# A change to a kernel

A Trainium2 kernel in raw Bass. Each change is traced through the code before it is run; then its result is given, and at the end why.

## The kernel

This version passes the check below. Parts that the changes do not touch are left out, as marked.

~~~python
from contextlib import ExitStack
import concourse.bass as bass
from concourse import mybir
ALU = mybir.AluOpType
ACT = mybir.ActivationFunctionType
AX = mybir.AxisListType
F32 = mybir.dt.float32
F32R = mybir.dt.float32r
I32 = mybir.dt.int32
U32 = mybir.dt.uint32
P = 128
B, S, D = 4, 256, 256
T = B * S
KC = D // P
NT = T // P
H, HD, TAPS = 16, 128, 4
# ... lines 17 to 20 left out
UPC = KC * INTER
LUTC = 2 * UPC + MT * D
LW = LUTC // H
LTURN = LUT // 2
# ... lines 25 to 30 stand in the diff
assert LW * H == LUTC and HD == P
C_ID, C_ONE, C_INV, C_STRICT, C_MASK, C_SEAM, C_COS, C_SIN, C_IOTA, C_TOK = 0, 128, 256, 384, 512, 640, 643, 899, 1155, 1187
C_SEL = 1195
# ... lines 34 to 43 stand in the diff
    def norm(tag, step, k=KC - 1):
        order = [t for t in ("n0", "r0", "n1", "n2", "n3", "n4")
                 if t not in {"mean": "r0 n4", "centred": "r0 n4", "scaled": "r0 n4", "out": "r0 n4", "sq": "r0", "var": "r0", "rows": "r0", "rows_sb": "r0"}
                 .get(step, "").split()]
# ... lines 48 to 53 stand in the diff
        with nc.sbuf_tensor(name, [P, cols], F32) as t:
            plain = t[:, :]
        return plain, sb(name + "_r", cols, F32R)
    with ctx:
        psum = ctx.enter_context(nc.psum_tensor("psum", [P, 8 * 512], F32))[:, :]
        def bank(i, n=512):
            return psum[:, i * 512:i * 512 + n]
# ... lines 61 to 66 stand in the diff
        iota_e, tok_id = cst[:, C_IOTA:C_IOTA + E], cst[:, C_TOK:C_TOK + NT]
        small = sb("small", 680)
        used = [0]
        def few(n):
            v = small[:, used[0]:used[0] + n]
            used[0] += n
            assert used[0] <= 640
            return v
        mod = [few(6 * KC * B), few(6 * KC * B)]
        msgn, mabs = few(6 * KC * B), few(6 * KC * B)
        stat, rstd, neg_half = few(NT), few(NT), few(2 * NT)
        ct = [few(KC * B), few(KC * B)]
        a_tok, a_head = few(H * NT), few(NT)
        ssq_s, rqk0, rqk1 = few(2 * NT), few(2 * NT), few(2 * NT)
        rqk = [rqk0, rqk1]
# ... lines 82 to 88 stand in the diff
        def carve(*sizes, base=0, of=arena):
            o, v = base, []
            for n in sizes:
                v.append(of[:, o:o + n])
                o += n
            assert o <= ARENA, o
            return v
# ... lines 96 to 108 left out
        ln_c, ln_sq, ln_b, rb, gsb, hsb0, hsb1, post_idx, post_tmp = carve(KC * T, KC * T, T, T, T, T, T, LPOST, 4 * LPOST)
# ... lines 110 to 115 left out
        pt_h, pt_l = carve(4 * 512, 4 * 512, base=11 * T, of=arena_r)
        code, scl, w10, w11 = carve(QKV, QKV, QKV, QKV, base=15 * T)
        wqh0, wqh1, wql0, wql1 = carve(QK, QK, QK, QK, base=15 * T + 4 * QKV, of=arena_r)
        (wo_c,) = carve(H * D, base=15 * T + 4 * QKV + 4 * QK)
        (wo_s,) = carve(H * D, base=9 * T)
# ... lines 121 to 136 stand in the diff
            return v.rearrange("p (b s) -> p b s", b=B)
        def by_tile(v, n=P):
            return v.rearrange("p (i t) -> p i t", t=n)
        def over_cols(v, n):
            return v.unsqueeze(2).broadcast_to([P, v.shape[1], n])
        def over_tiles(v, n):
            return v.unsqueeze(1).broadcast_to([P, n, v.shape[1]])
# ... lines 144 to 148 left out
        def mean_pe(pe, tag, changed=None):
# ... lines 150 to 155 left out
            i.then_inc(norm(tag, "mean")[0], 1)
        def select(i):
            return cst[:, C_SEL + 2 * NT - 1 - i:C_SEL + 4 * NT - 1 - i]
        def var_pe(pe, tag):
            for k in range(KC):
                pe.wait_ge(*norm(tag, "sq", k))
# ... lines 162 to 164 left out
            i.then_inc(norm(tag, "rows")[0], 1)
            pe.wait_ge(*norm(tag, "rows_sb"))
            nc.tensor.transpose(bank(3)[:, 0:2 * NT], ln_b[0:2 * NT, 0:P], ident[0:2 * NT, 0:2 * NT])\
                .then_inc(norm(tag, "var")[0], 1)
# ... lines 169 to 225 left out
        def slot(i):
            return psum[:, i * T:i * T + T]
# ... lines 228 to 246 left out
        def since(h, n):
            return not isinstance(h, int) or h >= n
# ... lines 249 to 251 left out
        def _(sp):
# ... lines 253 to 259 left out
            sp.dma_start(lut, a["lut"].broadcast_to([P, LUT])).then_inc(sg("in_lut"), 16)
            sp.dma_start(pre_idx.bitcast(I32), a["idx_pre"]).then_inc(sg("in_idx"), 16)
# ... lines 262 to 267 left out
            def lut_out(h, hh):
                sp.wait_ge(sg("a0_lut_add"), LTURN * (h + 1))
                sp.dma_start(lut_w[:, bass.ds(LPRE + hh * LW, LW)], lacc).then_inc(sg("a0_lut_out"), 16)
            def turn(h, hh, par, ahead):
                if since(h, 1):
                    sp.wait_ge(sg("a0_gm"), h)
                sp.dma_start(gate[:, 0:T], b_rows[bass.ds(h, 1), :].broadcast_to([P, T])).then_inc(sg("a0_b"), 16)
# ... lines 275 to 280 left out
                if ahead:
                    sp.wait_ge(sg("a0_z"), h + 1)
                    sp.dma_start(wh[par], a["w_qkvz"][h + 2]).then_inc(sg(f"a0_w{par}"), 16)
                if par == 1:
                    lut_out(h, hh)
# ... lines 286 to 291 stand in the diff
                turn(2 * i, i, 0, True)
                turn(2 * i + 1, i, 1, True)
            turn(H - 2, H // 2 - 1, 0, False)
            turn(H - 1, H // 2 - 1, 1, False)
            sp.wait_ge(sg("a0_z"), H)
            sp.wait_ge(sg("a0_lut_out"), 16 * (H // 2))
            sp.dma_start(wout, a["w_out"]).then_inc(sg("in_wout"), 16)
            sp.wait_ge(sg("a0_gT_sb"), H)
            sp.dma_start(post_idx.bitcast(I32), a["idx_post"]).then_inc(sg("in_idx"), 16)
            sp.wait_ge(sg("lut_post_dve"), LUT - 1)
            sp.wait_ge(sg("lut_post_pool"), LUT - 1)
            sp.wait_ge(sg("attn_out"), KC)
# ... lines 304 to 310 left out
            for g in range(4):
                sp.dma_start(wo_s[32 * g:32 * g + 32, :], a["wo_scales"][g:g + 1, :].broadcast_to([32, H * D]))\
                    .then_inc(sg("in_wo"), 16)
# ... lines 314 to 351 stand in the diff
            sp.wait_ge(sg("out_written"), 16 * KC)
        @block.tensor
        def _(pe):
# ... lines 355 to 370 left out
            def by_halves(dst, w_h, w_l, x_h, x_l, start, stop):
                nc.tensor.matmul(dst, w_l, x_h, start=start, stop=False, skip_group_check=True)
                nc.tensor.matmul(dst, w_h, x_l, start=False, stop=False, skip_group_check=True)
                return nc.tensor.matmul(dst, w_h, x_h, start=False, stop=stop, skip_group_check=True)
            pe.wait_ge(*norm("n0", "out"))
# ... lines 376 to 393 left out
            def turn(h, hh, par, st):
# ... lines 395 to 459 left out
                if 2 in st:
# ... lines 461 to 463 left out
                    for i in range(NT):
                        o = slot(1)[:, i * P:i * P + P]
                        m = nc.tensor.matmul(o, A[:, i * P:i * P + P], v_tok[:, i * P:i * P + P], start=True, stop=(i % 2 == 0),
                                             skip_group_check=True)
# ... lines 468 to 588 left out
            pe.wait_ge(sg("in_lo"), KC)
# ... lines 590 to 596 left out
            pe.wait_ge(sg("xr"), 1)
            for t in range(NT):
                for k in range(KC):
# ... lines 600 to 660 stand in the diff
            for l in range(2):
                nc.scalar.activation(ct[l], ct[l], ACT.Silu).then_inc(sg("silu_c"), 1)
            square_act(act, "n0", ln_c, ("n0", "centred"))
            act.wait_ge(sg("ba_ps"), 1)
            nc.scalar.activation(ba_sb, psum[0:2 * H, 4 * 512:4 * 512 + T], ACT.Copy).then_inc(sg("ba_sb"), 1)
            def turn(h, hh, par, st):
                def cw(w, j):
                    return par_in[:, bass.ds(M_CW + (w * H + h) * TAPS + j, 1)]
                def silu_and_tap(w, s, dst):
# ... lines 670 to 672 left out
                    nc.scalar.activation(by_batch(u[s])[:, :, PAD:PAD + S], by_batch(slot({"q": 0, "k": 1, "v": 0}[s])),
                                         ACT.Silu).then_inc(sg("a0_silu_" + s), 1)
                    act.wait_ge(sg("a0_silu_" + s), h + 1)
                    if s == "v":
                        if since(h, 2):
                            act.wait_ge(sg("a0_vT"), h - 1)
                    elif since(h, 1):
                        act.wait_ge(sg("a0_sw_" + s), 32 * h)
                        act.wait_ge(sg("a0_rc_" + s), h)
                        act.wait_ge(sg("a0_sq_" + s), h)
                    nc.scalar.activation(by_batch(dst), by_batch(u[s])[:, :, 0:S], ACT.Copy, scale=cw(w, 0))\
# ... lines 684 to 690 stand in the diff
                    act.wait_ge(sg("a0_gT"), h - 1)
                    nc.scalar.activation(G[:, bass.ds((h - 2) * T, T)], psum[:, 4 * 512:4 * 512 + T], ACT.Copy,
                                         scale=par_in[:, bass.ds(M_NW + h - 2, 1)]).then_inc(sg("a0_gT_sb"), 1)
                if 1 in st:
# ... lines 695 to 701 left out
                    act.wait_ge(sg("a0_z"), h + 1)
                    if since(h, 2):
                        act.wait_ge(sg("a0_gT"), h - 1)
                    nc.scalar.activation(sz[par], slot(1), ACT.Silu).then_inc(sg("a0_silu_z"), 1)
                    act.wait_ge(sg("a0_ab"), h + 1)
                    nc.scalar.activation(gate, gate, ACT.Tanh, scale=0.5).then_inc(sg("a0_tanh"), 1)
                if 2 in st:
                    act.wait_ge(sg("a0_vT"), h)
                    if since(h, 2):
                        act.wait_ge(sg("a0_o"), h - 1)
                    act.wait_ge(sg("a0_rqk"), h)
# ... lines 713 to 716 left out
                    m.then_inc(sg("a0_v_tok"), 1)
                    act.wait_ge(sg("a0_o"), h)
                    if since(h, 2):
                        act.wait_ge(sg("a0_sqo"), h - 1)
# ... lines 721 to 738 left out
            def turn1(h, hh, par, st):
# ... lines 740 to 752 left out
                def pt_upper(b):
                    act.wait_ge(sg("a1_T"), 4 * (h - 1) + b + 1)
                    nc.scalar.activation(pt_h[:, b * 512:b * 512 + 512], bank(6 + b % 2), ACT.Copy).then_inc(sg("a1_pt_hi"), 1)
                if 1 in st:
                    act.wait_ge(sg("a1_wmul"), h + 1)
                    nc.scalar.activation(w1_h[par], w1[par][:, 0:QK], ACT.Copy).then_inc(sg("a1_w_hi"), 1)
# ... lines 759 to 777 left out
                if 1 in st:
                    act.wait_ge(sg("a1_v"), h + 1)
                    nc.scalar.activation(v_h[par], slot(0), ACT.Copy).then_inc(sg("a1_hi"), 1)
            for k in range(KC):
                act.wait_ge(*norm("n2", "out", k))
                nc.scalar.activation(chunk(hh_h, k), chunk(h_t, k), ACT.Copy).then_inc(sg("in_hi"), 1)
# ... lines 784 to 825 stand in the diff
                dve.wait_ge(sg("mod_ps"), l + 1)
                n = KC * B
                done = sg("mod")
                nc.vector.tensor_copy(mod[l], bank(6 + l)[:, 0:6 * n]).then_inc(done, 1)
                dve.wait_ge(done, 4 * l + 1)
# ... lines 831 to 836 left out
                i.then_inc(done, 1)
                dve.wait_ge(done, 4 * l + 2)
# ... lines 839 to 841 left out
                i.then_inc(done, 1)
                dve.wait_ge(done, 4 * l + 3)
# ... lines 844 to 846 left out
                i.then_inc(done, 1)
                dve.wait_ge(done, 4 * l + 4)
# ... lines 849 to 910 left out
                    nc.vector.tensor_tensor(A, psum[:, 4 * 512:4 * 512 + BAND], gm, ALU.mult).then_inc(sg("a0_A"), 1)
# ... lines 912 to 973 left out
            def turn1(h, hh, par, st):
# ... lines 975 to 991 left out
                def lower(n, dst, src, upper, bias=None):
                    dve.wait_ge(sg("a1_hi"), 3 * h + n)
                    if bias is None:
                        m = nc.vector.tensor_tensor(dst, src, upper.bitcast(F32), ALU.subtract)
                    else:
                        m = nc.vector.scalar_tensor_tensor(dst, src, par_in[:, bass.ds(M_BQKV + bias, 1)], upper.bitcast(F32),
                                                           ALU.add, ALU.subtract)
                    m.then_inc(sg("a1_lo"), 1)
# ... lines 1000 to 1025 left out
                if 2 in st:
                    dve.wait_ge(sg("a1_o"), h)
                    nc.vector.tensor_scalar(G[:, bass.ds((h - 1) * T, T)], slot(1), par_in[:, bass.ds(M_BQKV + 2 * H + h - 1, 1)],
                                            None, ALU.add).then_inc(sg("a1_o_sb"), 1)
            turns1(dve, turn1)
            for k in range(KC):
                dve.wait_ge(sg("attn_out"), KC + k + 1)
# ... lines 1033 to 1040 left out
            dve.wait_ge(*norm("n4", "spread"))
            for k in range(KC):
                i = nc.vector.scalar_tensor_tensor(chunk(xr, k), chunk(h_t, k), par_in[:, M_RMS + k:M_RMS + k + 1],
                                                   psum[:, 4 * 512:4 * 512 + T], ALU.mult, ALU.mult)
            i.then_inc(sg("xr"), 1)
            link, step = sg("moe_link"), [0]
            def done(ins):
# ... lines 1048 to 1060 stand in the diff
            for t in range(NT):
                i = nc.vector.max(m8[:, t * 8:t * 8 + 8], ex[:, t * E:t * E + E])
            done(i)
            for t in range(NT):
# ... lines 1065 to 1124 stand in the diff
                pool.wait_ge(sg("lut_tmp"), j + 1)
                if j > 1:
                    pool.wait_ge(sg("lut_pre"), j - 1)
                nc.gpsimd.tensor_tensor(lut_w[:, 0:LPRE], pre_tmp[:, 0:LPRE] if j == 1 else lut_w[:, 0:LPRE],
                                        pre_tmp[:, j * LPRE:j * LPRE + LPRE], ALU.add).then_inc(sg("lut_pre"), 1)
            pool.wait_ge(*norm("n0", "out"))
# ... lines 1131 to 1133 left out
            i.then_inc(sg("pool_set"), 1)
            pool.wait_ge(sg("a_sb"), 1)
            pool.wait_ge(sg("in_cst"), 16)
            def turn(h, hh, par, st):
# ... lines 1138 to 1141 left out
                def add(js):
                    for j in js:
# ... lines 1144 to 1146 left out
                        if j == 1 and par == 0:
                            if since(h, 1):
                                pool.wait_ge(sg("a0_lut_out"), 16 * hh)
                            nc.gpsimd.tensor_tensor(lacc, lt[0], lt[1], ALU.add).then_inc(sg("a0_lut_add"), 2)
                        else:
                            pool.wait_ge(sg("a0_lut_add"), LTURN * h + j)
                            nc.gpsimd.tensor_tensor(lacc, lacc, lt[j], ALU.add).then_inc(sg("a0_lut_add"), 1)
                if 1 in st:
                    nc.gpsimd.tensor_copy(a_head, a_tok[:, bass.ds(h * NT, NT)]).then_inc(sg("a0_a"), 1)
# ... lines 1156 to 1161 left out
                    nc.gpsimd.tensor_tensor(blocks(gate), blocks(gate), over_cols(a_head, P), ALU.mult).then_inc(sg("a0_ab"), 1)
# ... lines 1163 to 1167 left out
                    nc.gpsimd.tensor_tensor(rqk[1 - par], ssq_s, neg_half, ALU.pow).then_inc(sg("a0_rqk"), 1)
                if 1 in st:
                    for j, s in enumerate("qk"):
                        pool.wait_ge(sg("a0_conv_" + s), 3 * h + 3)
                        if since(h, 1):
                            pool.wait_ge(sg("a0_S"), h)
# ... lines 1174 to 1185 left out
            def weights(h, par):
# ... lines 1187 to 1189 left out
                nc.gpsimd.tensor_tensor(w1[par], code, scl, ALU.mult).then_inc(sg("a1_wmul"), 1)
# ... lines 1191 to 1196 left out
            nc.gpsimd.tensor_tensor(wo_c, wo_c, wo_s, ALU.mult).then_inc(sg("a1_womul"), 1)
            rstd_pool(pool, "n2")
            weights_lower(0, 0)
            weights(1, 1)
            weights_lower(1, 1)
            with pool.Fori(1, H // 2) as i:
                for par in range(2):
# ... lines 1204 to 1241 stand in the diff
    from concourse.bass_utils import run_bass_kernel_spmd as _run
    x = {k: np.asarray(v) for k, v in inputs.items()}
    def rows(w):
        return np.ascontiguousarray(w.reshape(-1, P, w.shape[1]).transpose(1, 0, 2)).reshape(P, -1)
# ... lines 1246 to 1299 left out
    code_rows = nc.dram_tensor("code_rows", (NE, T), F32, kind="Internal").ap()
# ... lines 1301 to 1304 left out
~~~

## The check

Each version is built for the chip and then run in the instruction-level simulator with its race detector on. The run must end, and the outputs must be finite and agree with the reference within bounds. A version can fail by a data race, a semaphore race, a deadlock, NaN or inf, wrong values, a read of memory that it has not written, or a refusal by the build. The simulator fills memory that was never written with NaN and refuses most reads of bytes that still belong to an earlier tile.

## Change 1, to the kernel above

~~~diff
--- before.py
+++ after.py
@@ -25,6 +25,11 @@
 LPRE, LPOST = 2 * LW, 6 * LW
 E, TOPK, CAP = 32, 4, 256
 NE = E + 1
+ROW = D + E
+SLOTS = E * CAP
+NOWHERE = 1 << 20
+RING, WRING = 6, 4
+HALF = CAP // 2
 QKV = 3 * KC * P
 EW = 3 * D
 SCALE = float(HD) ** -0.5
@@ -34,10 +39,18 @@
 C_ALL = C_SEL + 4 * NT - 1
 M_CW, M_NW, M_WBA, M_BQKV, M_BO, M_RMS, M_GW = 0, 192, 208, 272, 320, 322, 324
 M_ALL = 324 + KC * E
+REUSED = {"moe_T": "a0_q", "moe_xT_0": "a0_k", "moe_xT_1": "a0_v", "moe_up_0": "a0_z", "moe_up_1": "a0_S", "moe_act": "a0_A",
+          "moe_silu": "a0_o", "moe_eo_0": "a0_g", "moe_eo_1": "a0_gT", "moe_down": "a0_vT", "moe_xt": "a0_v_tok",
+          "moe_sh_up": "a0_tanh", "moe_mask": "a0_gm", "moe_count": "a0_rqk", "moe_sum": "a0_ab", "moe_xt_ps": "a0_gT_sb",
+          "moe_sh_down": "a0_sqo", "moe_y0": "a0_silu_q", "moe_wov": "a0_silu_k", "moe_slot": "a0_silu_v",
+          "moe_dst": "a0_silu_z"}
 def build(nc, a, out, b_rows, code_rows):
     ctx = ExitStack()
+    slot_rows = nc.dram_tensor("slot_rows", (SLOTS, ROW), F32, kind="Internal").ap()
+    out_rows = nc.dram_tensor("out_rows", (T * TOPK, D), F32, kind="Internal").ap()
     named = {}
     def sg(name):
+        name = REUSED.get(name, name)
         if name not in named:
             named[name] = ctx.enter_context(nc.semaphore(name))
         return named[name]
@@ -48,6 +61,12 @@
         if step in ("centred", "sq", "scaled", "out"):
             return sg("norm_" + step), order.index(tag) * KC + k + 1
         return sg("norm_" + step), order.index(tag) + 1
+    def at(name, n):
+        return sg(name), n + (H if name in REUSED else 0)
+    def rows_back(t):
+        if t < RING:
+            return sg(f"moe_xb{t}"), 16 * (-(-(E - t) // RING) + 1)
+        return sg(f"moe_w{t - RING}"), 16 * (E // WRING + 1)
     def sb(name, cols, dt=F32):
         return ctx.enter_context(nc.sbuf_tensor(name, [P, cols], dt))[:, :]
     def twice(name, cols):
@@ -61,6 +80,7 @@
         x_t, h_t = sb("x_t", KC * T), sb("h_t", KC * T)
         cst, par_in = sb("cst", C_ALL), sb("par_in", M_ALL)
         lut_w, lut_w_r = twice("lut_w", LUTC)
+        nowhere, nil = sb("nowhere", ROW), sb("nil", D)
         ident, ones, inv_d = cst[:, C_ID:C_ID + P], cst[:, C_ONE:C_ONE + P], cst[:, C_INV:C_INV + P]
         strict, mask, seam = cst[:, C_STRICT:C_STRICT + P], cst[:, C_MASK:C_MASK + P], cst[:, C_SEAM:C_SEAM + PAD]
         cos_t, sin_t = cst[:, C_COS:C_COS + S], cst[:, C_SIN:C_SIN + S]
@@ -82,7 +102,7 @@
         ss_all = few(H * NT)
         nmax, rsum, rinv = few(8), few(8), few(8)
         lut = few(LUT)
-        a_star = few(2)
+        tok4 = few(NT)
         ARENA = 25408
         arena, arena_r = twice("arena", ARENA)
         G, halves = twice("G", H * T)
@@ -121,16 +141,23 @@
         hh_h, hh_l = lut_w_r[:, 0:KC * T], lut_w_r[:, KC * T:2 * KC * T]
         q_h, q_l, v_h, v_l = [qh0, qh1], [ql0, ql1], [vh0, vh1], [vl0, vl1]
         prob, w1, w1_h, w1_l = [p0, p1], [w10, w11], [wqh0, wqh1], [wql0, wql1]
-        (xr, we0, we1, cb0, cb1, sg0, sg1, aa0, aa1, ov, code_t, oh, lg, ex, mk, eqs, pos, tot, m8, mi, mif) = carve(
-            KC * T, EW, EW, T, T, T, T, T, T, T, T, NT * E, NT * E, NT * E, NT * E, NT * E, NT * E, NT * E,
-            NT * 8, NT * 8, NT * 8, base=5 * T)
-        we, code_b, sgl, aa = [we0, we1], [cb0, cb1], [sg0, sg1], [aa0, aa1]
-        xr_h, xr_l = halves[:, 0:KC * T], halves[:, KC * T:2 * KC * T]
-        aa_h = [halves[:, (2 * KC + i) * T:(2 * KC + i + 1) * T] for i in range(2)]
-        aa_l = [halves[:, (2 * KC + 2 + i) * T:(2 * KC + 3 + i) * T] for i in range(2)]
-        eh = [halves[:, (2 * KC + 4) * T + i * EW:(2 * KC + 4) * T + i * EW + EW] for i in range(2)]
-        el = [halves[:, (2 * KC + 4) * T + (2 + i) * EW:(2 * KC + 4) * T + (3 + i) * EW] for i in range(2)]
-        t_star = small[0:1, 640:640 + NE].bitcast(I32)
+        (xr, we0, we1, we2, we3) = carve(KC * T, EW, EW, EW, EW, base=5 * T)
+        we = [we0, we1, we2, we3]
+        moe_tiles = carve(*[2 * ROW] * RING, *[2 * CAP] * 2, *[CAP] * 4, *[2 * D] * RING, T, D, base=10 * T)
+        xb, moe_tiles = moe_tiles[:RING], moe_tiles[RING:]
+        xT, sgl, aa, eo = moe_tiles[0:2], moe_tiles[2:4], moe_tiles[4:6], moe_tiles[6:6 + RING]
+        wov_t, over = moe_tiles[6 + RING:]
+        (eqall, prod, lg, ex, mk, rank, val, far, m8, mi, mif, slot_f, slot_i, w4, mx, sm) = carve(
+            TOPK * NT * E, TOPK * NT * E, *[NT * E] * 6, NT * 8, NT * 8, NT * 8, NT * TOPK, NT * TOPK, NT * TOPK, NT, NT,
+            base=10 * T + RING * 2 * ROW + 4 * CAP + 4 * CAP + RING * 2 * D + T + D)
+        def carve_g(o, *sizes):
+            v = []
+            for n in sizes:
+                v.append(G[:, o:o + n])
+                o += n
+            assert o <= H * T
+            return v
+        wsh, sgs, aas, y0, xt, o4 = carve_g(0, EW, T, T, KC * T, NT * ROW, NT * TOPK * D)
         def chunk(t, k):
             return t[:, k * T:(k + 1) * T]
         def by_batch(v):
@@ -286,6 +313,11 @@
                     if ahead:
                         sp.wait_ge(sg("a0_lut_tmp"), LTURN * (h + 1))
                         sp.dma_start(lidx_i, a["idx"][hh + 1]).then_inc(sg("a0_idx"), 16)
+                sp.dma_start(slot_rows.rearrange("(h p r) c -> h p r c", h=H, p=P)[h],
+                             nowhere.unsqueeze(1).broadcast_to([P, SLOTS // (H * P), ROW])).then_inc(sg("moe_fill"), 16)
+                sp.dma_start(out_rows.rearrange("(h p r) c -> h p r c", h=H, p=P)[h],
+                             nil.unsqueeze(1).broadcast_to([P, T * TOPK // (H * P), D])).then_inc(sg("moe_fill"), 16)
+            sp.wait_ge(sg("pool_fill"), 1)
             turn(0, 0, 0, True)
             turn(1, 0, 1, True)
             with sp.Fori(1, H // 2 - 1) as i:
@@ -314,38 +346,34 @@
             with sp.Fori(1, H) as h:
                 sp.wait_ge(sg("a1_wmul"), h)
                 load1(h)
-            def load_up(e, par):
-                sp.dma_start(we[par][:, 0:2 * D], a["w_moe"][e][:, 0:2 * D]).then_inc(sg(f"moe_w13_{par}"), 16)
-            def load_down(e, par):
-                sp.dma_start(we[par][:, 2 * D:EW], a["w_moe"][e][:, 2 * D:EW]).then_inc(sg(f"moe_w2_{par}"), 16)
-            def load_code(e, par):
-                sp.dma_start(code_b[par], code_rows[bass.ds(e, 1), :].broadcast_to([P, T])).then_inc(sg(f"moe_c{par}"), 16)
             sp.wait_ge(sg("a1_o"), H)
-            for e in range(2):
-                load_up(e, e)
-                load_down(e, e)
-            sp.wait_ge(sg("moe_codeT"), 1)
-            sp.dma_start(code_rows, code_t[0:NE, :]).then_inc(sg("code_rows"), 16)
-            sp.wait_ge(sg("code_rows"), 16)
-            for e in range(2):
-                load_code(e, e)
-            for e in range(2):
-                sp.wait_ge(sg("moe_w13_lo"), e + 1)
-                load_up(e + 2, e)
-            def load_e(e, par, ahead=True):
-                sp.wait_ge(sg("moe_act"), 2 * (e - 1))
-                load_code(e, par)
-                sp.wait_ge(sg("moe_w2_lo"), e - 1)
-                load_down(e, par)
-                if ahead:
-                    sp.wait_ge(sg("moe_w13_lo"), e + 1)
-                    load_up(e + 2, par)
-            with sp.Fori(1, NE // 2 - 1) as i:
-                load_e(2 * i, 0)
-                load_e(2 * i + 1, 1)
-            load_e(NE - 3, 0)
-            load_e(NE - 2, 1, ahead=False)
-            load_e(NE - 1, 0, ahead=False)
+            for e in range(WRING):
+                sp.dma_start(we[e], a["w_moe"][e]).then_inc(sg(f"moe_w{e}"), 16)
+            sp.wait_ge(sg("attn_out"), 2 * KC)
+            sp.dma_start(wsh, a["w_moe"][E]).then_inc(sg("moe_wsh"), 16)
+            def load_rows(e):
+                sp.dma_start(xb[e % RING].rearrange("p (r c) -> p r c", c=ROW),
+                             slot_rows[e * CAP:(e + 1) * CAP, :].rearrange("(r p) c -> p r c", p=P))\
+                    .then_inc(sg(f"moe_xb{e % RING}"), 16)
+            sp.wait_ge(*at("moe_in", 16 * NT * TOPK))
+            for e in range(RING):
+                load_rows(e)
+            for e in range(E):
+                sp.wait_ge(*at("moe_eo_1", e + 1))
+                sp.dma_start(code_rows[e:e + 1, 0:D], eo[e % RING][P - 1:P, D:2 * D]).then_inc(sg(f"moe_sc{e % RING}"), 16)
+                if e + WRING < E:
+                    sp.wait_ge(*at("moe_down", e + 1))
+                    sp.dma_start(we[e % WRING], a["w_moe"][e + WRING]).then_inc(sg(f"moe_w{e % WRING}"), 16)
+                if e >= 2 and e - 2 + RING < E:
+                    sp.wait_ge(*at(f"moe_sc{(e - 2) % RING}", 48 * ((e - 2) // RING + 1)))
+                    load_rows(e - 2 + RING)
+            for r in range(RING):
+                sp.wait_ge(*at(f"moe_sc{r}", 48 * (-(-(E - r) // RING))))
+            sp.dma_start(over[0:E, :], code_rows[0:E, 0:D]).then_inc(sg("in_over"), 16)
+            for t in range(NT):
+                sp.dma_start(o4[:, t * TOPK * D:(t + 1) * TOPK * D],
+                             out_rows[t * P * TOPK:(t + 1) * P * TOPK, :].rearrange("(p j) c -> p (j c)", j=TOPK))\
+                    .then_inc(rows_back(t)[0], 16)
             for k in range(KC):
                 sp.wait_ge(sg("y_out"), k + 1)
                 sp.dma_start(out[:, k * T:(k + 1) * T], chunk(x_t, k)).then_inc(sg("out_written"), 16)
@@ -600,61 +628,89 @@
                     i = nc.tensor.matmul(bank(4)[:, t * E:t * E + E], xr[:, k * T + t * P:k * T + t * P + P],
                                          par_in[:, M_GW + k * E:M_GW + k * E + E], start=(k == 0), stop=(k == KC - 1))
             i.then_inc(sg("moe_logits"), 1)
-            pe.wait_ge(sg("in_hi"), KC + 1)
-            pe.wait_ge(sg("in_lo"), KC + 1)
-            def up_e(e, par):
-                pe.wait_ge(sg("moe_w13_hi"), e + 1)
-                pe.wait_ge(sg("moe_w13_lo"), e + 1)
-                for j, (ready, done) in enumerate((("moe_silu", "moe_g"), ("moe_gu", "moe_u"))):
-                    if since(e, 1):
-                        pe.wait_ge(sg(ready), e)
-                    for n in range(2):
-                        for k in range(KC):
-                            w, c = slice(k * D + j * P, k * D + j * P + P), slice(k * T + n * 512, k * T + n * 512 + 512)
-                            i = by_halves(slot(j)[:, n * 512:n * 512 + 512], eh[par][:, w], el[par][:, w], xr_h[:, c], xr_l[:, c],
-                                          k == 0, k == KC - 1)
-                    i.then_inc(sg(done), 1)
-            up_e(0, 0)
-            pe.wait_ge(sg("moe_mask"), 1)
-            nc.tensor.matmul(bank(5)[:, 0:NT * E], strict, mk, start=True, stop=True)
-            nc.tensor.matmul(bank(6)[:, 0:NT * E], ones, mk, start=True, stop=True).then_inc(sg("moe_count"), 1)
-            pe.wait_ge(sg("moe_oh"), 1)
             for t in range(NT):
-                i = nc.tensor.matmul(bank(7)[0:1, 0:E], tok_id[:, t:t + 1], oh[:, t * E:t * E + E], start=(t == 0), stop=(t == NT - 1))
-            i.then_inc(sg("moe_star_ps"), 1)
-            pe.wait_ge(sg("moe_code"), 1)
+                for k in range(KC):
+                    i = nc.tensor.transpose(bank(t // 2)[:, (t % 2) * D + k * P:(t % 2) * D + k * P + P],
+                                            xr[:, k * T + t * P:k * T + t * P + P], ident)
+                if t % 2:
+                    i.then_inc(sg("moe_xt_ps"), 1)
+            pe.wait_ge(*at("moe_wsh", 16))
+            for j in range(2):
+                pe.wait_ge(*at("moe_xt", 2 * j + 2))
+                for n in range(2):
+                    for k in range(KC):
+                        i = nc.tensor.matmul(bank(2 * j + n), wsh[:, k * D + j * P:k * D + j * P + P],
+                                             xr[:, k * T + n * 512:k * T + n * 512 + 512], start=(k == 0), stop=(k == KC - 1))
+                i.then_inc(sg("moe_sh_up"), 1)
+            pe.wait_ge(*at("moe_mask", 1))
+            for s in range(NT):
+                i = nc.tensor.matmul(bank(5)[:, s * E:NT * E], ones if s else strict, mk[:, 0:(NT - s) * E], start=(s == 0),
+                                     stop=(s == NT - 1), skip_group_check=True)
+            i.then_inc(sg("moe_count"), 1)
+            pe.wait_ge(*at("moe_wov", 1))
             for t in range(NT):
-                i = nc.tensor.transpose(psum[0:E, 4 * 512 + t * P:4 * 512 + t * P + P],
-                                        ex[:, t * E:t * E + E], ident)
-            i.then_inc(sg("moe_codeT_ps"), 1)
-            def down_e(e, par, first=False, last=False):
-                pe.wait_ge(sg("moe_w2_hi"), e + 1)
-                pe.wait_ge(sg("moe_w2_lo"), e + 1)
-                pe.wait_ge(sg("moe_hi"), e + 1)
-                pe.wait_ge(sg("moe_lo"), e + 1)
+                i = nc.tensor.transpose(psum[0:E, 6 * 512 + t * P:6 * 512 + t * P + P], far[:, t * E:t * E + E], ident)
+            i.then_inc(sg("moe_wov_ps"), 1)
+            pe.wait_ge(*at("moe_sh_act", 1))
+            for m in range(KC):
+                for n in range(2):
+                    i = nc.tensor.matmul(bank(2 * m + n), wsh[:, 2 * D + m * P:2 * D + m * P + P], aas[:, n * 512:n * 512 + 512],
+                                         start=True, stop=True)
+                i.then_inc(sg("moe_sh_down"), 1)
+            def turn_rows(e):
+                pe.wait_ge(*at(f"moe_xb{e % RING}", 16 * (e // RING + 1)))
+                if e >= 2:
+                    pe.wait_ge(*at("moe_xT_0", e - 1))
+                    pe.wait_ge(*at("moe_xT_1", e - 1))
+                for k in range(KC):
+                    for r in range(2):
+                        i = nc.tensor.transpose(bank(e % 2)[:, k * CAP + r * P:k * CAP + r * P + P],
+                                                xb[e % RING][:, r * ROW + k * P:r * ROW + k * P + P], ident)
+                i.then_inc(sg("moe_T"), 1)
+            def up_e(e):
+                pe.wait_ge(*at(f"moe_w{e % WRING}", 16 * (e // WRING + 1)))
+                pe.wait_ge(*at("moe_xT_0", e + 1))
+                pe.wait_ge(*at("moe_xT_1", e + 1))
+                if e >= 2:
+                    pe.wait_ge(*at("moe_act", e - 1))
+                for j in range(2):
+                    for k in range(KC):
+                        i = nc.tensor.matmul(bank(2 + e % 2)[:, j * CAP:(j + 1) * CAP],
+                                             we[e % WRING][:, k * D + j * P:k * D + j * P + P],
+                                             xT[e % 2][:, k * CAP:(k + 1) * CAP], start=(k == 0), stop=(k == KC - 1))
+                    i.then_inc(sg(f"moe_up_{j}"), 1)
+            def down_e(e):
+                pe.wait_ge(*at("moe_act", e + 1))
+                if e >= 2:
+                    pe.wait_ge(*at("moe_eo_0", e - 1))
+                    pe.wait_ge(*at("moe_eo_1", e - 1))
+                for r in range(2):
+                    i = nc.tensor.matmul(bank(6 + e % 2)[:, r * D:(r + 1) * D], aa[e % 2][:, r * P:(r + 1) * P],
+                                         we[e % WRING][:, 2 * D:EW], start=True, stop=True)
+                i.then_inc(sg("moe_down"), 1)
+            pe.wait_ge(*at("moe_y0", KC))
+            pe.wait_ge(*at("moe_wov_sb", 1))
+            turn_rows(0)
+            turn_rows(1)
+            up_e(0)
+            for e in range(E):
+                if e + 2 < E:
+                    turn_rows(e + 2)
+                if e + 1 < E:
+                    up_e(e + 1)
+                down_e(e)
+            pe.wait_ge(sg("in_over"), 16)
+            for m in range(KC):
+                for n in range(2):
+                    nc.tensor.matmul(bank(2 * m + n), over[0:E, m * P:m * P + P], wov_t[0:E, n * 512:n * 512 + 512],
+                                     start=True, stop=False, skip_group_check=True)
+            for t in range(NT):
+                pe.wait_ge(*at("moe_sum", TOPK * (t + 1)))
                 for m in range(KC):
-                    for n in range(2):
-                        w, c = slice(2 * D + m * P, 2 * D + m * P + P), slice(n * 512, n * 512 + 512)
-                        i = by_halves(bank(4 + 2 * m + n), eh[par][:, w], el[par][:, w], aa_h[par][:, c], aa_l[par][:, c],
-                                      first, last)
-                    if last or m == KC - 1:
-                        i.then_inc(sg("moe_down"), 1)
-            up_e(1, 1)
-            up_e(2, 0)
-            pe.wait_ge(sg("moe_codeT"), 1)
-            pe.wait_ge(sg("moe_star"), 1)
-            down_e(0, 0, first=True)
-            up_e(3, 1)
-            down_e(1, 1)
-            with pe.Fori(2, NE // 2) as i:
-                up_e(2 * i, 0)
-                down_e(2 * i - 2, 0)
-                up_e(2 * i + 1, 1)
-                down_e(2 * i - 1, 1)
-            up_e(NE - 1, 0)
-            down_e(NE - 3, 0)
-            down_e(NE - 2, 1)
-            down_e(NE - 1, 0, last=True)
+                    i = nc.tensor.matmul(psum[:, m * T + t * P:m * T + t * P + P],
+                                         o4[:, t * TOPK * D + m * P:t * TOPK * D + m * P + P], ident,
+                                         start=False, stop=(t % 4 == 3), skip_group_check=True)
+            i.then_inc(sg("moe_routed"), 1)
         @block.scalar
         def _(act):
             act.wait_ge(sg("in_c"), 32)
@@ -684,7 +740,7 @@
                         .then_inc(sg("a0_tap_" + s), 1)
                 if 1 in st:
                     if not since(h, 1):
-                        act.wait_ge(sg("pool_set"), 3)
+                        act.wait_ge(sg("pool_set"), 2)
                         act.wait_ge(sg("in_par"), 16)
                     silu_and_tap(0, "q", cq)
                 if 3 in st:
@@ -784,42 +840,38 @@
             turns1(act, turn1)
             square_act(act, "n3", ln_c, ("n3", "centred"))
             square_act(act, "n4", h_t, ("n3", "out"))
-            def upper_13(e, par, hh):
-                act.wait_ge(sg(f"moe_w13_{par}"), 16 * (hh + 1))
-                if since(e, 2):
-                    act.wait_ge(sg("moe_u"), e - 1)
-                nc.scalar.activation(eh[par][:, 0:2 * D], we[par][:, 0:2 * D], ACT.Copy).then_inc(sg("moe_w13_hi"), 1)
-            act.wait_ge(sg("attn_out"), 2 * KC)
-            upper_13(0, 0, 0)
-            upper_13(1, 1, 0)
-            act.wait_ge(sg("xr"), 1)
-            nc.scalar.activation(xr_h, xr, ACT.Copy).then_inc(sg("in_hi"), 1)
-            act.wait_ge(sg("moe_shifted"), 1)
+            act.wait_ge(*at("moe_shifted", 1))
             nc.scalar.activation(ex, lg, ACT.Exp).then_inc(sg("moe_exp"), 1)
-            act.wait_ge(sg("moe_codeT_ps"), 1)
-            act.wait_ge(sg("pool_set"), 4)
-            nc.scalar.activation(code_t[0:E, :], psum[0:E, 4 * 512:4 * 512 + T], ACT.Copy).then_inc(sg("moe_codeT"), 1)
-            def expert(e, par, hh, ahead=True):
-                act.wait_ge(sg("moe_g"), e + 1)
-                if since(e, 2):
-                    act.wait_ge(sg("moe_gu"), e - 1)
-                nc.scalar.activation(sgl[par], slot(0), ACT.Silu).then_inc(sg("moe_silu"), 1)
-                act.wait_ge(sg(f"moe_w2_{par}"), 16 * (hh + 1))
-                if since(e, 2):
-                    act.wait_ge(sg("moe_down"), e - 1)
-                nc.scalar.activation(eh[par][:, 2 * D:EW], we[par][:, 2 * D:EW], ACT.Copy).then_inc(sg("moe_w2_hi"), 1)
-                act.wait_ge(sg("moe_act"), 2 * (e + 1))
-                nc.scalar.activation(aa_h[par], aa[par], ACT.Copy).then_inc(sg("moe_hi"), 1)
-                if ahead:
-                    upper_13(e + 2, par, hh + 1)
-            expert(0, 0, 0)
-            expert(1, 1, 0)
-            with act.Fori(1, NE // 2 - 1) as i:
-                expert(2 * i, 0, i)
-                expert(2 * i + 1, 1, i)
-            expert(NE - 3, 0, NE // 2 - 1)
-            expert(NE - 2, 1, NE // 2 - 1, ahead=False)
-            expert(NE - 1, 0, NE // 2, ahead=False)
+            for i in range(NT // 2):
+                act.wait_ge(*at("moe_xt_ps", i + 1))
+                nc.scalar.activation(by_tile(xt, ROW)[:, 2 * i:2 * i + 2, 0:D], by_tile(bank(i), D), ACT.Copy)\
+                    .then_inc(sg("moe_xt"), 1)
+            act.wait_ge(*at("moe_sh_up", 1))
+            nc.scalar.activation(sgs, slot(0), ACT.Silu).then_inc(sg("moe_sh_silu"), 1)
+            act.wait_ge(*at("moe_wov_ps", 1))
+            nc.scalar.activation(wov_t[0:E, :], psum[0:E, 6 * 512:6 * 512 + T], ACT.Copy).then_inc(sg("moe_wov_sb"), 1)
+            def rows_e(e):
+                act.wait_ge(*at("moe_T", e + 1))
+                if e >= 2:
+                    act.wait_ge(*at("moe_up_1", e - 1))
+                nc.scalar.activation(xT[e % 2][:, 0:CAP], bank(e % 2)[:, 0:CAP], ACT.Copy).then_inc(sg("moe_xT_0"), 1)
+            def silu_e(e):
+                act.wait_ge(*at("moe_up_0", e + 1))
+                if e >= 2:
+                    act.wait_ge(*at("moe_act", e - 1))
+                nc.scalar.activation(sgl[e % 2], bank(2 + e % 2)[:, 0:CAP], ACT.Silu).then_inc(sg("moe_silu"), 1)
+            rows_e(0)
+            rows_e(1)
+            silu_e(0)
+            for e in range(E):
+                if e + 2 < E:
+                    rows_e(e + 2)
+                if e + 1 < E:
+                    silu_e(e + 1)
+                act.wait_ge(*at("moe_down", e + 1))
+                if e >= RING:
+                    act.wait_ge(*at(f"moe_sc{e % RING}", 48 * (e // RING)))
+                nc.scalar.activation(eo[e % RING][:, 0:D], bank(6 + e % 2)[:, 0:D], ACT.Copy).then_inc(sg("moe_eo_0"), 1)
         @block.vector
         def _(dve):
             def modulation(l):
@@ -1048,13 +1100,20 @@
                 step[0] += 1
                 ins.then_inc(link, 1)
                 dve.wait_ge(link, step[0])
-            v3 = {"lg": by_tile(lg, E), "ex": by_tile(ex, E), "mk": by_tile(mk, E), "eq": by_tile(eqs, E), "pos": by_tile(pos, E)}
-            mx, sm = m8[:, 0:NT], m8[:, NT:2 * NT]
-            dve.wait_ge(sg("moe_logits"), 1)
+            v3 = {"lg": by_tile(lg, E), "ex": by_tile(ex, E), "mk": by_tile(mk, E), "rank": by_tile(rank, E),
+                  "val": by_tile(val, E)}
+            eq4, prod4 = (v.rearrange("p (j t e) -> p j t e", j=TOPK, e=E) for v in (eqall, prod))
+            m8v = by_tile(m8, 8)[:, :, 0:TOPK]
+            w4v = by_tile(w4, TOPK)
+            def over_choices(v):
+                return v.rearrange("p (t e) -> p t e", e=E).unsqueeze(1).broadcast_to([P, TOPK, NT, E])
+            nc.vector.tensor_scalar(tok4, tok_id, float(TOPK), None, ALU.mult)
+            nc.vector.tensor_scalar(far[:, 0:E], iota_e, float(CAP), None, ALU.mult)
+            dve.wait_ge(*at("moe_logits", 1))
             done(nc.vector.tensor_reduce(mx, by_tile(bank(4, NT * E), E), AX.X, ALU.max))
             nc.vector.tensor_tensor(v3["lg"], by_tile(bank(4, NT * E), E), over_cols(mx, E), ALU.subtract)\
                 .then_inc(sg("moe_shifted"), 1)
-            dve.wait_ge(sg("moe_exp"), 1)
+            dve.wait_ge(*at("moe_exp", 1))
             done(nc.vector.tensor_reduce(sm, v3["ex"], AX.X, ALU.add))
             done(nc.vector.reciprocal(sm, sm))
             done(nc.vector.tensor_tensor(v3["ex"], v3["ex"], over_cols(sm, E), ALU.mult))
@@ -1065,60 +1124,80 @@
                 i = nc.vector.max_index(mi.bitcast(U32)[:, t * 8:t * 8 + 8], m8[:, t * 8:t * 8 + 8], ex[:, t * E:t * E + E])
             done(i)
             done(nc.vector.tensor_copy(mif, mi.bitcast(U32)))
-            for j in range(TOPK):
-                dst = v3["mk"] if j == 0 else v3["eq"]
-                done(nc.vector.tensor_tensor(dst, over_tiles(iota_e, NT), over_cols(by_tile(mif, 8)[:, :, j], E), ALU.is_equal))
-                if j:
-                    done(nc.vector.tensor_tensor(mk, mk, eqs, ALU.add))
-            nc.vector.tensor_scalar(tot, mk, 1.0, None, ALU.mult).then_inc(sg("moe_mask"), 1)
+            done(nc.vector.tensor_tensor(eq4, iota_e.unsqueeze(1).unsqueeze(1).broadcast_to([P, TOPK, NT, E]),
+                                         by_tile(mif, 8)[:, :, 0:TOPK].rearrange("p t j -> p j t").unsqueeze(3)
+                                         .broadcast_to([P, TOPK, NT, E]), ALU.is_equal))
+            nc.vector.tensor_reduce(v3["mk"], eq4.rearrange("p j t e -> p t e j"), AX.X, ALU.add).then_inc(sg("moe_mask"), 1)
+            dve.wait_ge(*at("moe_mask", 1))
+            done(nc.vector.tensor_tensor(prod4, eq4, iota_e[:, 0:TOPK].unsqueeze(2).unsqueeze(3).broadcast_to([P, TOPK, NT, E]),
+                                         ALU.mult))
+            done(nc.vector.tensor_reduce(v3["rank"], prod4.rearrange("p j t e -> p t e j"), AX.X, ALU.add))
+            nc.vector.tensor_tensor(by_tile(xt.bitcast(I32), ROW)[:, :, D:ROW], v3["rank"], over_cols(tok4, E), ALU.add)\
+                .then_inc(sg("moe_dst"), 1)
+            done(nc.vector.tensor_reduce(sm, m8v, AX.X, ALU.add))
+            done(nc.vector.reciprocal(sm, sm))
+            nc.vector.tensor_tensor(w4v, m8v, over_cols(sm, TOPK), ALU.mult)
+            dve.wait_ge(*at("moe_mask", 1))
             done(nc.vector.tensor_tensor(ex, ex, mk, ALU.mult))
-            done(nc.vector.tensor_reduce(sm, v3["ex"], AX.X, ALU.add))
-            done(nc.vector.reciprocal(sm, sm))
             done(nc.vector.tensor_tensor(v3["ex"], v3["ex"], over_cols(sm, E), ALU.mult))
-            dve.wait_ge(sg("moe_count"), 1)
-            done(nc.vector.tensor_copy(tot, bank(6, NT * E)))
-            for t in range(1, NT - 1):
-                done(nc.vector.tensor_tensor(tot[:, t * E:t * E + E], tot[:, t * E:t * E + E], tot[:, (t - 1) * E:t * E], ALU.add))
-            nc.vector.tensor_copy(pos[:, 0:E], bank(5)[:, 0:E])
-            done(nc.vector.tensor_tensor(pos[:, E:NT * E], bank(5)[:, E:NT * E], tot[:, 0:(NT - 1) * E], ALU.add))
-            nc.vector.scalar_tensor_tensor(oh, pos, float(CAP - 1), mk, ALU.is_equal, ALU.mult).then_inc(sg("moe_oh"), 1)
-            done(nc.vector.tensor_scalar(eqs, pos, float(CAP), -2.0, ALU.is_ge, ALU.mult))
-            nc.vector.scalar_tensor_tensor(ex, eqs, 1.0, ex, ALU.add, ALU.mult).then_inc(sg("moe_code"), 1)
-            dve.wait_ge(sg("pool_set"), 2)
-            dve.wait_ge(sg("moe_star_ps"), 1)
-            done(nc.vector.tensor_copy(t_star[:, 0:E], bank(7)[0:1, 0:E]))
-            nc.vector.tensor_scalar(m8, m8, 1.0, None, ALU.mult).then_inc(sg("moe_star"), 1)
-            def expert(e, par, hh):
-                dve.wait_ge(sg("moe_u"), e + 1)
-                dve.wait_ge(sg("moe_silu"), e + 1)
-                dve.wait_ge(sg(f"moe_c{par}"), 16 * (hh + 1))
-                if since(e, 2):
-                    dve.wait_ge(sg("moe_lo"), e - 1)
-                nc.vector.tensor_tensor(aa[par], slot(1), sgl[par], ALU.mult).then_inc(sg("moe_gu"), 1)
-                star = dve.value_load(t_star[0:1, bass.ds(e, 1)], min_val=0, max_val=T - 1)
-                dve.wait_ge(sg("moe_gu"), e + 1)
-                nc.vector.tensor_copy(a_star[:, 0:1], aa[par][:, bass.ds(star, 1)]).then_inc(sg("moe_star_sb"), 1)
-                dve.wait_ge(sg("moe_star_sb"), e + 1)
-                nc.vector.tensor_scalar(ov, code_b[par], 0.0, a_star[:, 0:1], ALU.min, ALU.mult)
-                nc.vector.scalar_tensor_tensor(aa[par], code_b[par], 0.0, aa[par], ALU.max, ALU.mult).then_inc(sg("moe_act"), 1)
-                dve.wait_ge(sg("moe_act"), 2 * e + 1)
-                nc.vector.tensor_tensor(aa[par], aa[par], ov, ALU.subtract).then_inc(sg("moe_act"), 1)
-            expert(0, 0, 0)
-            expert(1, 1, 0)
-            with dve.Fori(1, NE // 2) as i:
-                expert(2 * i, 0, i)
-                expert(2 * i + 1, 1, i)
-            expert(NE - 1, 0, NE // 2)
-            for k in range(KC):
-                dve.wait_ge(sg("moe_down"), NE + k)
-                nc.vector.tensor_tensor(chunk(ln_c, k), psum[:, (4 + 2 * k) * 512:(6 + 2 * k) * 512], chunk(h_t, k), ALU.add)\
-                    .then_inc(sg("y"), 1)
+            dve.wait_ge(*at("moe_count", 1))
+            count = bank(5, NT * E)
+            done(nc.vector.tensor_tensor(v3["val"], by_tile(count, E), far[:, 0:E].unsqueeze(1).broadcast_to([P, NT, E]), ALU.add))
+            done(nc.vector.tensor_scalar(rank, count, float(CAP), float(NOWHERE), ALU.is_ge, ALU.mult))
+            done(nc.vector.tensor_tensor(val, val, rank, ALU.add))
+            done(nc.vector.tensor_tensor(prod4, eq4, over_choices(val), ALU.mult))
+            done(nc.vector.tensor_reduce(slot_f.rearrange("p (j t) -> p j t", j=TOPK), prod4, AX.X, ALU.add))
+            nc.vector.tensor_copy(slot_i.bitcast(I32), slot_f).then_inc(sg("moe_slot"), 1)
+            nc.vector.scalar_tensor_tensor(far, count, float(CAP), ex, ALU.is_ge, ALU.mult).then_inc(sg("moe_wov"), 1)
+            dve.wait_ge(*at("moe_sh_up", 2))
+            dve.wait_ge(*at("moe_sh_silu", 1))
+            nc.vector.tensor_tensor(aas, slot(1), sgs, ALU.mult).then_inc(sg("moe_sh_act"), 1)
+            for k in range(KC):
+                dve.wait_ge(*at("moe_sh_down", k + 1))
+                nc.vector.tensor_tensor(chunk(y0, k), slot(k), chunk(h_t, k), ALU.add).then_inc(sg("moe_y0"), 1)
+            def rows_e(e):
+                dve.wait_ge(*at("moe_T", e + 1))
+                if e >= 2:
+                    dve.wait_ge(*at("moe_up_1", e - 1))
+                nc.vector.tensor_copy(xT[e % 2][:, CAP:2 * CAP], bank(e % 2)[:, CAP:2 * CAP]).then_inc(sg("moe_xT_1"), 1)
+            def act_e(e):
+                dve.wait_ge(*at("moe_up_1", e + 1))
+                dve.wait_ge(*at("moe_silu", e + 1))
+                if e >= 2:
+                    dve.wait_ge(*at("moe_down", e - 1))
+                nc.vector.tensor_tensor(aa[e % 2], bank(2 + e % 2)[:, CAP:2 * CAP], sgl[e % 2], ALU.mult)\
+                    .then_inc(sg("moe_act"), 1)
+            rows_e(0)
+            rows_e(1)
+            act_e(0)
+            for e in range(E):
+                if e + 2 < E:
+                    rows_e(e + 2)
+                if e + 1 < E:
+                    act_e(e + 1)
+                dve.wait_ge(*at("moe_down", e + 1))
+                if e >= RING:
+                    dve.wait_ge(*at(f"moe_sc{e % RING}", 48 * (e // RING)))
+                nc.vector.tensor_copy(eo[e % RING][:, D:2 * D], bank(6 + e % 2)[:, D:2 * D]).then_inc(sg("moe_eo_1"), 1)
+            for t in range(NT):
+                rows = o4[:, t * TOPK * D:(t + 1) * TOPK * D]
+                dve.wait_ge(*rows_back(t))
+                nc.vector.tensor_scalar(rows[:, 0:D], rows[:, 0:D], w4[:, t * TOPK:t * TOPK + 1], None, ALU.mult)\
+                    .then_inc(sg("moe_sum"), 1)
+                for j in range(1, TOPK):
+                    dve.wait_ge(*at("moe_sum", TOPK * t + j))
+                    nc.vector.scalar_tensor_tensor(rows[:, 0:D], rows[:, j * D:(j + 1) * D], w4[:, t * TOPK + j:t * TOPK + j + 1],
+                                                   rows[:, 0:D], ALU.mult, ALU.add).then_inc(sg("moe_sum"), 1)
+            dve.wait_ge(*at("moe_routed", 1))
+            for k in range(KC):
+                nc.vector.tensor_tensor(chunk(ln_c, k), slot(k), chunk(y0, k), ALU.add).then_inc(sg("y"), 1)
                 dve.wait_ge(sg("y"), 2 * KC + k + 1)
                 residual_dve(dve, "y_out", 1, GB, ln_c, k)
         @block.gpsimd
         def _(pool):
             nc.gpsimd.memset(neg_half, -0.5).then_inc(sg("pool_set"), 1)
-            nc.gpsimd.memset(small[0:1, 640:640 + NE].bitcast(I32), 0).then_inc(sg("pool_set"), 1)
+            nc.gpsimd.memset(nil, 0.0)
+            nc.gpsimd.memset(nowhere.bitcast(I32), NOWHERE).then_inc(sg("pool_fill"), 1)
             pool.wait_ge(sg("pool_set"), 1)
             rstd_pool(pool, "n0")
             for j in range(1, LUT):
@@ -1204,38 +1283,24 @@
                     weights(2 * i + par, par)
                     weights_lower(2 * i + par, par)
             rstd_pool(pool, "n3")
-            pool.wait_ge(*norm("n3", "out"))
-            nc.gpsimd.memset(code_t[E:NE, :], 1.0).then_inc(sg("pool_set"), 1)
-            pool.wait_ge(sg("pool_set"), 4)
             rstd_pool(pool, "n4")
-            def lower_13(e, par):
-                pool.wait_ge(sg("moe_w13_hi"), e + 1)
-                if since(e, 2):
-                    pool.wait_ge(sg("moe_u"), e - 1)
-                nc.gpsimd.tensor_tensor(el[par][:, 0:2 * D], we[par][:, 0:2 * D], eh[par][:, 0:2 * D].bitcast(F32), ALU.subtract)\
-                    .then_inc(sg("moe_w13_lo"), 1)
-            def lower(e, par, ahead=True):
-                pool.wait_ge(sg("moe_w2_hi"), e + 1)
-                if since(e, 2):
-                    pool.wait_ge(sg("moe_down"), e - 1)
-                nc.gpsimd.tensor_tensor(el[par][:, 2 * D:EW], we[par][:, 2 * D:EW], eh[par][:, 2 * D:EW].bitcast(F32),
-                                        ALU.subtract).then_inc(sg("moe_w2_lo"), 1)
-                pool.wait_ge(sg("moe_hi"), e + 1)
-                nc.gpsimd.tensor_tensor(aa_l[par], aa[par], aa_h[par].bitcast(F32), ALU.subtract).then_inc(sg("moe_lo"), 1)
-                if ahead:
-                    lower_13(e + 2, par)
-            lower_13(0, 0)
-            lower_13(1, 1)
-            pool.wait_ge(sg("in_hi"), KC + 1)
-            nc.gpsimd.tensor_tensor(xr_l, xr, xr_h.bitcast(F32), ALU.subtract).then_inc(sg("in_lo"), 1)
-            lower(0, 0)
-            lower(1, 1)
-            with pool.Fori(1, NE // 2 - 1) as i:
-                lower(2 * i, 0)
-                lower(2 * i + 1, 1)
-            lower(NE - 3, 0)
-            lower(NE - 2, 1, ahead=False)
-            lower(NE - 1, 0, ahead=False)
+            pool.wait_ge(*at("moe_fill", 2 * 16 * H))
+            pool.wait_ge(*at("moe_dst", 1))
+            pool.wait_ge(*at("moe_slot", 1))
+            for t in range(NT):
+                pool.wait_ge(*at("moe_xt", t // 2 + 1))
+                for j in range(TOPK):
+                    nc.gpsimd.indirect_dma_start(
+                        slot_rows, bass.IndirectOffsetOnAxis(slot_i.bitcast(I32)[:, j * NT + t:j * NT + t + 1], 0),
+                        xt[:, t * ROW:(t + 1) * ROW], None, bounds_check=SLOTS - 1, oob_is_err=False).then_inc(sg("moe_in"), 16)
+            for e in range(E):
+                for r in range(2):
+                    pool.wait_ge(*at(f"moe_eo_{r}", e + 1))
+                    c = r * ROW + D + e
+                    nc.gpsimd.indirect_dma_start(
+                        out_rows, bass.IndirectOffsetOnAxis(xb[e % RING].bitcast(I32)[:, c:c + 1], 0),
+                        eo[e % RING][:, r * D:(r + 1) * D], None, bounds_check=T * TOPK - 1, oob_is_err=False)\
+                        .then_inc(sg(f"moe_sc{e % RING}"), 16)
 def kernel(**inputs):
     import numpy as np
     import concourse.bacc as _bacc
~~~

### Trace

1. Hunks in order.
- Constants: `ROW`=288, `SLOTS`=8192, `NOWHERE`=2^20, `RING`=6, `WRING`=4.
- `REUSED` maps 21 moe names onto a0 semaphores; `at` adds H=16; `rows_back` reuses xb/w semaphores. DRAM `slot_rows`, `out_rows` are new.
- SBUF `nowhere` (288 columns) and `nil` (256) are new; `a_star` becomes `tok4`.
- Arena carve: four `we`, six `xb`, two `xT`, `sgl`, `aa`, six `eo`, `wov_t`, `over`, routing tables; G carve: `wsh sgs aas y0 xt o4`.
- SP: fills per turn, weight ring, row loads, gather of results.
- PE: transposes, shared expert on banks 0-3, counts on bank 5, overflow weights on banks 6-7, expert loop, final sum.
- ACT, DVE, Pool: matching halves; `pool_set` wait 3 becomes 2; Pool issues indirect DMAs.

2. Does the carve fit? The base of the tables is 10240+3456+1024+1024+3072+1024+256 = 20096. Sizes are 2048+1536+192+96+16 = 3888, ending at 23984, under 25408. In G: 768+1024+1024+2048+2304+8192 = 15360, under 16384. Both close.

3. Does SBUF fit? Printed tensors: 4096 (`x_t`,`h_t`) + 25408 + 16384 + 1226 + 388 + 680 + 544 = 48726 fp32 columns, plus `lut_w` of LUTC. `hh_l` needs LUTC at least 4096, giving 52822 columns or 211288 bytes, against about 208 KiB. That leaves about 1,500 bytes if LUTC is 4096; LUTC up to about 4480 fits. `INTER` and `MT` are left out, so the total is not formed. This stays an open risk.

4. Early weight loads: `we[e]` now spans 7168 to 10240 after `a1_o >= H`. `wo_s` starts at 9216, but `a1_womul` is issued before the Pool weights loop, which the last heads need. `hsb1` and `post_idx` share the range; the use of `post_idx` by the LUT part ends before phase 1, as the waits on `lut_post_*` show. The phase-1 carve lines are left out, so any other tenant of 8704 to 10240 cannot be judged.

5. Fills: 16 turns × 2 DMAs × 16 = 512, equal to `2 * 16 * H`. `pool_fill` gates the first turn. The `nil` memset carries no increment, but each Q7 core runs its share in order and `nowhere` completes only when all eight are done, so it covers `nil`. `pool_set`: neg_half is 1, the line `i.then_inc(sg("pool_set"), 1)` is 2, and ACT waits 2. Closed.

6. Does each reused semaphore end at exactly 16? `a0_z` (`wait H`), `a0_gT_sb` (`wait H`), `a0_tanh`, `a0_ab`, `a0_silu_*`, `a0_v_tok`, `a0_A` and `a0_rqk` show one increment per head. `a0_gm`, `a0_o`, `a0_S`, `a0_vT` are waited at h or h-1, consistent with one. The increments of `a0_q`, `a0_k`, `a0_v`, `a0_g` and `a0_sqo` are left out. No printed line contradicts 16. Names pass through `sg`, so `f"moe_up_{j}"` maps too.

7. Routing. `eq4` is [P,4,8,32], three free dims. `mk` sums over j; `rank` gives the choice number; index columns get 4·tok+j as int32. Bank 5: s=0 writes all 256 columns with `strict`, s=1..7 adds `ones @ mk` shifted by s, giving strict in-tile plus all prior tiles. `val` = count + 256·e, plus 2^20 when count ≥ 256. Overflow and empty rows exceed the bounds and are dropped. Slot layout `(j t)` matches `j * NT + t`. `far[:, 0:E]` is read into `val` before `far` is overwritten. `sm` keeps the reciprocal of the top-four sum for both `w4` and `ex`. Closed.

8. Shared expert banks. Transposes fill banks 0-3, two tiles per bank. The j=0 matmuls on banks 0,1 wait `moe_xt` 2; j=1 on banks 2,3 waits 4. The down matmuls wait `moe_sh_act`, which follows both the Silu of slot 0 and the read of slot 1. Expert work waits `moe_y0` 2 and `moe_wov_sb`. Closed.

9. Expert loop, e=0: PE transposes 0 and 1, up 0, transposes 2 (xT counts ≥ 1), up 1, down 0 (act 1). DVE: rows 0,1, act 0, rows 2 (`moe_up_1` ≥ 1), act 1, copy of down 0. No cycle. e=6: ACT and DVE wait `moe_sc0` ≥ 48, made of two scatters and one SP row copy. SP loads rows 6 at e=2 after `moe_sc0` 48, which implies the index column of `xb[0]` was consumed. PE needs rows 6 at trip 4. e=31: no loads remain. Weight e+4 loads after down e, whose earlier up e also read that buffer. A faster engine may add to `moe_sc` above 48k, but only after 48k was complete. Closed.

10. `rows_back`: `xb0` has six loads, so 16·7; `xb2` has five, so 16·6; `w0` has eight, so 16·9. The code gives these. o4 rows are 4·tok+j, matching `w4`. `out_rows` rows never scattered hold `nil` zeros. Closed.

11. Overflow: `code_rows[e]` takes eo partition 127 of half 1, slot 255. An empty slot 255 gives finite data from tiny values, times zero weight. The final matmuls start each of banks 0-3 once, then add identity products with `start=False`; bits are set across each bank by the 512-column matmul. Closed.

12. Bank sharing inside the loop. ACT reads `bank(e % 2)[:, 0:CAP]` while DVE reads columns 256 to 511 of that bank. Also `moe_up_0` is raised after j=0, so ACT Silu can read bank 2+e%2 while PE writes j=1 there. The Trainium skill's PSUM page says two engines on one bank × quadrant raise PSUM_COLLISION on silicon, even at disjoint columns and read with read. Bytes are disjoint. Whether the simulator's detector works by bytes or by bank is not stated. This is a real exposure on the chip and the strongest candidate here.

13. Scatters to `slot_rows`: 32 DMAs in flight with unique slots, none reading. A detector that took the whole tensor as written would object; actual rows are disjoint. The reader waits the full 512 plus nothing reused, after all of them. Scatters to `out_rows` also name distinct rows.

14. Weighing: arithmetic, counts and buffer turns all close. What remains is the bank sharing of step 12 first, then the space sum of step 3 and hidden head counts. The riskiest new access is the reload of `xb` under the scatter's index, closed by the wait `48 * ((e - 2) // RING + 1)`. A pass is the likelier forecast, with a bank conflict as the main alternative.

Verdict before the run: it passes the check (chance of passing: 64 in 100).

### Result

The version failed with a data race.

~~~text
PsumBankConflict: PSUM bank conflict (core 0): Activation READ(psum) and the earlier DVE READ(psum) both use PSUM bank 0, partitions 0-31, and nothing orders them: the earlier instruction is DVE instruction #1179 and engine Activation is only synchronized with DVE instructions through #1178.
Prior Instruction I-4649 : DVE TensorCopy wait:S[a0_q]>=17 out=[dt.float32@arena_set+13952:[[25408, 128], [1, 256]]] in=[dt.float32@psum_set+256:[[4096, 128], [1, 256]]]  update:S[a0_v]++1
Current Instruction I-3312 : ACT Activation wait:S[a0_q]>=17 out=[dt.float32@arena_set+13696:[[25408, 128], [1, 256]]] in=[dt.float32@psum_set:[[4096, 128], [1, 256]], 0, 1, 0] func=ActivationFunctionType.Copy  update:S[a0_k]++1
~~~

## Trying a fix

Step 12 found it: both `a0_q >= 17` waits are `moe_T` for e=0, and Activation and DVE then read bank 0 unordered. Banks 6 and 7 repeat it in the `eo` copies; `moe_up_0` exposes banks 2 and 3. Each pair needs an order.

~~~diff
--- before.py
+++ after.py
@@ -857,5 +857,5 @@
                 nc.scalar.activation(xT[e % 2][:, 0:CAP], bank(e % 2)[:, 0:CAP], ACT.Copy).then_inc(sg("moe_xT_0"), 1)
             def silu_e(e):
-                act.wait_ge(*at("moe_up_0", e + 1))
+                act.wait_ge(*at("moe_up_1", e + 1))
                 if e >= 2:
                     act.wait_ge(*at("moe_act", e - 1))
@@ -1160,4 +1160,5 @@
                 if e >= 2:
                     dve.wait_ge(*at("moe_up_1", e - 1))
+                dve.wait_ge(*at("moe_xT_0", e + 1))
                 nc.vector.tensor_copy(xT[e % 2][:, CAP:2 * CAP], bank(e % 2)[:, CAP:2 * CAP]).then_inc(sg("moe_xT_1"), 1)
             def act_e(e):
@@ -1179,4 +1180,5 @@
                 if e >= RING:
                     dve.wait_ge(*at(f"moe_sc{e % RING}", 48 * (e // RING)))
+                dve.wait_ge(*at("moe_eo_0", e + 1))
                 nc.vector.tensor_copy(eo[e % RING][:, D:2 * D], bank(6 + e % 2)[:, D:2 * D]).then_inc(sg("moe_eo_1"), 1)
             for t in range(NT):
~~~

DVE now follows Activation on banks 0, 1, 6 and 7, and the Silu follows both halves of the up product on banks 2 and 3. PE already waits for both readers before it reuses a bank. Activation issues rows e+2, Silu e+1 and copy e in the order DVE needs them, so no cycle forms, and no space is added. The main risk is a later fault in the scatters, the shared `moe_sc` counts or the final sum, which the first stop hid. Chance of passing: 75 in 100.

The patched version stopped with an error in the simulator.

~~~text
RuntimeError: Attempt to update semaphore #149 moe_sc0 but it's being used by a software dma
~~~

### A second try, on top of the first

The bank conflict is gone, so the first cause held; a fault it hid now shows. The simulator refuses an update of `moe_sc0` while a software DMA uses it. Pool's two scatters raise `moe_sc{e % RING}` by 16 each, and `indirect_dma_start` on Pool is a software DMA. For the same expert the change lets SP's copy into `code_rows` raise that semaphore too, after `moe_eo_1` alone, so at e=0 it lands beside the scatters. All six ring semaphores share the slip. A repair can leave them to Pool, at 32 per use, and count the copies elsewhere. `moe_wsh` is raised only by SP and stands at 16 before the loop. With one copy in flight, copy e completes at `16 * (e + 2)`, and no semaphore is added.

~~~diff
--- before.py
+++ after.py
@@ -361,13 +361,15 @@
             for e in range(E):
                 sp.wait_ge(*at("moe_eo_1", e + 1))
-                sp.dma_start(code_rows[e:e + 1, 0:D], eo[e % RING][P - 1:P, D:2 * D]).then_inc(sg(f"moe_sc{e % RING}"), 16)
+                sp.wait_ge(*at("moe_wsh", 16 * (e + 1)))
+                sp.dma_start(code_rows[e:e + 1, 0:D], eo[e % RING][P - 1:P, D:2 * D]).then_inc(sg("moe_wsh"), 16)
                 if e + WRING < E:
                     sp.wait_ge(*at("moe_down", e + 1))
                     sp.dma_start(we[e % WRING], a["w_moe"][e + WRING]).then_inc(sg(f"moe_w{e % WRING}"), 16)
                 if e >= 2 and e - 2 + RING < E:
-                    sp.wait_ge(*at(f"moe_sc{(e - 2) % RING}", 48 * ((e - 2) // RING + 1)))
+                    sp.wait_ge(*at(f"moe_sc{(e - 2) % RING}", 32 * ((e - 2) // RING + 1)))
                     load_rows(e - 2 + RING)
             for r in range(RING):
-                sp.wait_ge(*at(f"moe_sc{r}", 48 * (-(-(E - r) // RING))))
+                sp.wait_ge(*at(f"moe_sc{r}", 32 * (-(-(E - r) // RING))))
+            sp.wait_ge(*at("moe_wsh", 16 * (E + 1)))
             sp.dma_start(over[0:E, :], code_rows[0:E, 0:D]).then_inc(sg("in_over"), 16)
             for t in range(NT):
@@ -871,5 +873,5 @@
                 act.wait_ge(*at("moe_down", e + 1))
                 if e >= RING:
-                    act.wait_ge(*at(f"moe_sc{e % RING}", 48 * (e // RING)))
+                    act.wait_ge(*at(f"moe_sc{e % RING}", 32 * (e // RING)))
                 nc.scalar.activation(eo[e % RING][:, 0:D], bank(6 + e % 2)[:, 0:D], ACT.Copy).then_inc(sg("moe_eo_0"), 1)
         @block.vector
@@ -1179,5 +1181,6 @@
                 dve.wait_ge(*at("moe_down", e + 1))
                 if e >= RING:
-                    dve.wait_ge(*at(f"moe_sc{e % RING}", 48 * (e // RING)))
+                    dve.wait_ge(*at(f"moe_sc{e % RING}", 32 * (e // RING)))
+                    dve.wait_ge(*at("moe_wsh", 16 * (e - RING + 2)))
                 dve.wait_ge(*at("moe_eo_0", e + 1))
                 nc.vector.tensor_copy(eo[e % RING][:, D:2 * D], bank(6 + e % 2)[:, D:2 * D]).then_inc(sg("moe_eo_1"), 1)
~~~

Only Pool now raises `moe_sc`. DVE waits for copy e-6 before it rewrites that half of `eo`, and SP waits for all 32 copies, count 528, before it loads `over`. PE's wait for 16 precedes every later increment of `moe_wsh`. The copies need nothing from later trips, so no cycle forms. What remains is the tail: the `out_rows` scatters, the gather into `o4` and the final sum. Chance of passing: 77 in 100.

The patched version passed the check.

The run confirms that the order by bank and Pool's sole use of the `moe_sc` semaphores pass together; the patched version was not run on a chip. Both faults are cured. Given up are the overlap of the two engines inside a bank, Silu beside the second up half, and more than one `code_rows` copy in flight. No run tested the `eo` wait, the Silu wait or the new copy counts alone.

## Why change 1 failed

The first rule comes from the message and the PSUM page: two engines may not use one bank on the same partitions unordered, even read against read. Before the change, ACT's Silu read `slot(0)` and DVE the product's `slot(1)`, two banks each, and PE signalled each slot only when it was whole.

The second rule comes from the simulator's error: a semaphore that a software DMA is using takes no update from anything else. Before the change, the expert loop's DMAs were all issued by SP.

The bank fault is real on the chip wherever the two reads overlap in time. The PSUM page reports ScalarE-read against VectorE-read on one bank and quadrant, disjoint columns included: with the two streams made to overlap, `PSUM_COLLISION` (status 1004) came on 20 of 20 executes, and colliding readers mostly get wrong data. The failing version on a chip was not run. For the shared semaphore only the simulator's refusal is shown; its message does not name the updater, but in the printed code SP's copy is the only one besides Pool's scatters.

The trace in hindsight. Step 12 found the exact pair and cited the bank × quadrant rule. It then leaned on "Bytes are disjoint" and left open whether the detector works by bytes or by bank. Step 14 turned that into a forecast of a pass, although the rule just cited makes the unordered pair a fault; the list of failures names a data race without saying whether a bank conflict counts, and the result shows that it does.

Step 12 also missed the third place, where both engines copy halves of `bank(6 + e % 2)` after the same `moe_down`. Step 9 called the loop closed after checking counts and cycles without asking which engines shared a bank.

The same step counted `moe_sc0` as "two scatters and one SP row copy" and got 48 right, but did not ask who may raise a semaphore that Pool's scatters use. That was the second fault, which the first had hidden.

The second conflict named in step 12, PE writing j=1 against ACT's Silu, was never reported by a run; in the patched version the Silu waits for `moe_up_1`. Step 3's open space risk did not materialise, since the version reached the simulator.

To carry over. When a change splits the evacuation of one PSUM bank between ScalarE and VectorE, or signals a reader before the second half of the bank is written, look for a wait between the engines by bank and quadrant; disjoint columns do not separate them. When it adds DMAs issued from Pool, check that nothing else raises their semaphore; a right total is not enough.
